# A change to a kernel

A Trainium2 kernel in raw Bass. Each change is traced through the code before it is run; then its result is given, and at the end why.

## The inputs

From the reference program:

~~~python
kernel_name = 'mk_cond_seq_d4_seqx_r4_dba1d1'
~~~

The reference program's inputs, by name, type and shape:

~~~text
x: float32 [16, 256, 256]
cond_1024: float32 [16, 256]
L0_cond_ln_g: float32 [256]
L0_cond_ln_b: float32 [256]
L0_cond_W1: float32 [256, 256]
L0_cond_b1: float32 [256]
L0_cond_W2: float32 [256, 8192]
L0_cond_b2: float32 [8192]
L1_cond_adaln_mamba_w: float32 [256, 768]
L1_cond_adaln_mamba_b: float32 [768]
L1_cond_adaln_mlp_w: float32 [256, 768]
L1_cond_adaln_mlp_b: float32 [768]
L1_cond_mlp_w1: float32 [256, 512]
L1_cond_mlp_w2: float32 [256, 512]
L1_cond_mlp_w3: float32 [512, 256]
L1_cond_fwd_in_w: float32 [256, 1024]
L1_cond_fwd_xproj_w: float32 [512, 640]
L1_cond_fwd_dt_bias: float32 [512]
L1_cond_fwd_A_log: float32 [512, 64]
L1_cond_fwd_D: float32 [512]
L1_cond_fwd_out_w: float32 [512, 256]
L1_cond_bwd_in_w: float32 [256, 1024]
L1_cond_bwd_xproj_w: float32 [512, 640]
L1_cond_bwd_dt_bias: float32 [512]
L1_cond_bwd_A_log: float32 [512, 64]
L1_cond_bwd_D: float32 [512]
L1_cond_bwd_out_w: float32 [512, 256]
L2_cond_W_mod: float32 [256, 1536]
L2_cond_b_mod: float32 [1536]
L2_cond_W_qkv: float32 [256, 3072]
L2_cond_W_out: float32 [1024, 256]
L2_cond_b_out: float32 [256]
L2_cond_W1: float32 [256, 1024]
L2_cond_b1: float32 [1024]
L2_cond_W2: float32 [1024, 256]
L2_cond_b2: float32 [256]
L3_cond_Wqkv: float32 [256, 768]
L3_cond_bqkv: float32 [768]
L3_cond_Wproj: float32 [256, 256]
L3_cond_bproj: float32 [256]
L3_cond_W1: float32 [256, 1024]
L3_cond_b1: float32 [1024]
L3_cond_W2: float32 [1024, 256]
L3_cond_b2: float32 [256]
L3_cond_Wt: float32 [256, 1536]
L3_cond_bt: float32 [1536]
L3_cond_g1: float32 [256]
L3_cond_be1: float32 [256]
L3_cond_g2: float32 [256]
L3_cond_be2: float32 [256]
~~~

## The kernel

This version passes the check below. Parts that the changes do not touch are left out, as marked.

~~~python
import numpy as np
from contextlib import ExitStack
import concourse.bass as bass
from concourse import mybir
F32 = mybir.dt.float32
BF16 = mybir.dt.bfloat16
ALU = mybir.AluOpType
ACT = mybir.ActivationFunctionType
AX = mybir.AxisListType
P = 128
NB, T, D = 16, 256, 256
PAIR = 2
UNITS = NB // PAIR
N = PAIR * T
FC = D // P
RANK = 8
DI = 2 * D
IC = DI // P
S = 64
PARTS = 3
# ... lines 21 to 23 left out
Q = 4
QR = P // Q
# ... lines 26 to 28 left out
PADH = 32
MLP = 1024
VEC = {}
def _columns():
    at = 0
# ... lines 34 to 41 left out
NVEC = _columns()
# ... lines 43 to 46 left out
NMOD = 36
def wait(eng, sem, value):
    if isinstance(value, int) and value <= 0:
        return
    eng.wait_ge(sem, value)
# ... lines 52 to 58 left out
def conditioning(nc, ctx, io, keep, scratch):
    sems = []
    GB = P // 4
    keep["az"] = ctx.enter_context(nc.sbuf_tensor("az", [P, 2 * IC, PARTS, PAIR, PAIR, S], BF16))
    with ExitStack() as c:
        def sb(name, shape, dt=F32):
            return c.enter_context(nc.sbuf_tensor(name, shape, dt))
# ... lines 66 to 70 left out
        ones, ident = sb("c_ones", [P, P]), sb("c_ident", [P, P])
# ... lines 72 to 77 left out
        sq = sb("c_sq", [P, FC, NB])
# ... lines 79 to 93 left out
        ones_set, pad_set, ident_set, mean_mm, xc_done, sq_done, var_mm, rstd_done, xn_done, hn_done = (
            sem(n) for n in ("ones", "pad", "ident", "mean", "xc", "sq", "var", "rstd", "xn", "hn"))
        ln_done, hid_mm, hid_done, sil_done, wa_mm, war_done, wat_mm, bb_mm, bb_done = (
# ... lines 97 to 100 left out
        with nc.Block() as block:
            @block.sync
            def _(sp):
# ... lines 104 to 113 left out
                at = 0
# ... lines 115 to 218 left out
            def _(dve):
# ... lines 220 to 257 left out
                for j in range(3):
                    dve.wait_ge(modt_mm, j + 1)
                    dve.tensor_tensor(
                        mod[:].rearrange("p (g j q) b -> p j g q b", g=3, j=3)[:, j],
                        pm[:, j, :].rearrange("p (q g w) -> p g q w", q=4, w=GB)[:, 0:3, :, 0:NB],
                        vec[:, mb:mb + NMOD].rearrange("p (g j q) -> p j g q", g=3, j=3)[:, j, :, :, None].to_broadcast(
                            [P, 3, 4, NB]), ALU.add).then_inc(mod_done, 1)
                dve.wait_ge(mod_done, 3)
                for name in ("m_sc", "p_sc", "a2_sc", "f2_sc", "a3_sc", "f3_sc"):
                    dve.tensor_scalar(mod[:, MOD[name]:MOD[name] + 2, :], mod[:, MOD[name]:MOD[name] + 2, :],
                                      1.0, None, ALU.add).then_inc(one_done, 1)
                dve.wait_ge(one_done, 6)
                k = 0
                for g, be, sc, sh in (("g1", "be1", "a3_sc", "a3_sh"), ("g2", "be2", "f3_sc", "f3_sh")):
                    for ch in range(FC):
                        dve.scalar_tensor_tensor(mod[:, MOD[sh] + ch, :], mod[:, MOD[sc] + ch, :],
                                                 vec[:, VEC[be][0] + ch:VEC[be][0] + ch + 1],
                                                 mod[:, MOD[sh] + ch, :], ALU.mult, ALU.add).then_inc(fold, 1)
                        dve.wait_ge(fold, k + 1)
                        dve.tensor_scalar(mod[:, MOD[sc] + ch, :], mod[:, MOD[sc] + ch, :],
                                          vec[:, VEC[g][0] + ch:VEC[g][0] + ch + 1], None, ALU.mult).then_inc(fold, 1)
                        k += 2
    release(nc, sems)
def prepare(nc, ctx, io, keep, scratch):
    sems = []
    with ExitStack() as c:
        def sb(name, shape, dt=F32):
            return c.enter_context(nc.sbuf_tensor("p_" + name, shape, dt))
# ... lines 286 to 288 left out
        vec, mod, wa = keep["vec"], keep["mod"], keep["wa"]
        ones = sb("ones", [P, P])
# ... lines 291 to 305 stand in the diff
        skip = sb("skip", [P, IC, N])
        pre = sb("pre", [P, IC, N])
        sp_ = sb("soft", [P, IC, N])
        dt_ = sb("dt", [P, IC, N])
        u = sb("u", [P, IC, N])
        dp = sb("dp", [P, IC, PARTS, N], BF16)
# ... lines 312 to 325 stand in the diff
            body(0, True, True)
            with eng.Fori(1, UNITS - 2) as i:
                body(i, True, True)
            body(UNITS - 2, True, False)
# ... lines 330 to 342 stand in the diff
                def reload(i):
                    wait(sp, s["x1_done"], i + 1)
                    load(i + 1)
                def store_gate(i, r):
                    n = 2 * i + r
                    wait(sp, s["sz_done"], IC * n + IC)
                    sp.dma_start(scratch["SZ"][r, i], sz[:]).then_inc(s["sz_out"], 16)
                    wait(sp, s["skip_done"], IC * n + IC)
                    sp.dma_start(scratch["SK"][r, i], skip[:]).then_inc(s["skip_out"], 16)
                def store_bc(i, r):
                    n = 2 * i + r
                    wait(sp, s["cs_done"], 2 * n + 2)
                    sp.dma_start(scratch["C2"][r, i], cs[:]).then_inc(s["cs_out"], 16)
                    wait(sp, s["bz2"], 2 * n + 2)
                    wait(sp, s["bz1"], 2 * n + 2)
                    for j in range(PARTS):
                        for m in range(PARTS):
                            sp.dma_start(scratch["B3"][r, i, m, j].rearrange("b c t f -> t (b c) f"),
                                         bz[:, m].rearrange("t k c s -> t k (c s)")).then_inc(s["bz_out"], 16)
                def store_dt(i, r):
                    wait(sp, s["dp2"], 2 * i + r + 1)
                    for m in range(IC):
                        sp.dma_start(scratch["D3"][r, m, i].rearrange("j b c d t -> d (j b c) t"),
                                     dp[:, m].rearrange("p j (k t) -> p (j k) t", t=TS)).then_inc(s["dp_out"], 16)
                def store_u(i, r):
                    wait(sp, s["up2"], 2 * i + r + 1)
                    for m in range(IC):
                        sp.dma_start(scratch["U3"][r, m, i].rearrange("j b c t d -> t (j b c) d"),
                                     up[:, :, :, m * P:(m + 1) * P].rearrange("p j k d -> p (j k) d")
                                     ).then_inc(s["up_out"], 16)
                load(0)
                for r in range(2):
# ... lines 375 to 382 stand in the diff
                for j in range(PARTS):
                    for m in range(PARTS):
                        for b in range(PAIR):
                            sp.dma_start(scratch["A3"][:, m, j, b].rearrange("n d f -> d n f"),
                                         keep["az"][:, :, m, b].rearrange("p n c s -> p n (c s)")).then_inc(s["a_out"], 16)
                def unit(i, more, reads):
                    if later(i):
                        store_dt(i - 1, 1)
                    store_gate(i, 0)
                    if later(i):
# ... lines 393 to 405 left out
                sp.wait_ge(s["x1_out"], 16 * UNITS)
# ... lines 407 to 413 left out
            def _(pool):
                pool.memset(ident[:], 0.0).then_inc(s["z1"], 1)
# ... lines 416 to 428 stand in the diff
                def low1(i):
# ... lines 430 to 473 stand in the diff
                        for k in range(FC):
                            mm = pe.matmul(g0[:, m, :], in_w[r][:, k, m * P:(m + 1) * P], h[r][:, k, :],
                                           start=(k == 0), stop=(k == FC - 1))
                    mm.then_inc(s["xs_mm"], 1)
                def to_z(i, r, columns):
                    n = 2 * i + r
                    for m in columns:
                        if m >= 2:
                            wait(pe, s["sz_done"], IC * n + m - 1)
                        elif r == 0:
# ... lines 484 to 489 stand in the diff
                            mm = pe.matmul(g1[:, m % 2, :], in_w[r][:, k, DI + m * P:DI + (m + 1) * P], h[r][:, k, :],
                                           start=(k == 0), stop=(k == FC - 1))
                        mm.then_inc(s["z_mm"], 1)
                def to_dt(i, r):
                    wait(pe, s["xs_done"], 2 * i + r + 1)
                    for m in range(IC):
                        for k in range(IC):
                            mm = pe.matmul(g0[:, m, :], xp_w[r][:, k, m * P:(m + 1) * P], xs[r][:, k, :],
                                           start=(k == 0), stop=(k == IC - 1))
                    mm.then_inc(s["dt_mm"], 1)
                def to_bc(i, r):
# ... lines 501 to 524 stand in the diff
                        mm = pe.transpose(g1[:, q % 2, m * P:(m + 1) * P], u[:, m, q * P:(q + 1) * P], ident[:])
                    mm.then_inc(s["ut_mm"], 1)
                pe.wait_ge(s["const"], 2)
                low1(0)
                up1(0)
                low2(0)
                up2(0)
                mean(0)
                var(0)
                pe.wait_ge(s["w_in"], 16 * 8)
# ... lines 535 to 540 stand in the diff
                        turn_u(i - 1, 1, 0)
                        turn_u(i - 1, 1, 1)
                    if more:
                        up1(i + 1)
                    if later(i):
                        turn_u(i - 1, 1, 2)
# ... lines 547 to 555 stand in the diff
                        up2(i + 1)
                    to_z(i, 1, range(2))
                    if more:
# ... lines 559 to 563 left out
                    turn_u(i, 0, 1)
                    to_dt(i, 1)
                    turn_u(i, 0, 2)
# ... lines 567 to 579 stand in the diff
                def square(i):
                    wait(act, s["xc_done"], i + 1)
                    act.activation(sq[:], xc[:], ACT.Square).then_inc(s["sq_done"], 1)
                def deviation(i):
                    wait(act, s["var_mm"], i + 1)
                    wait(act, s["xn_done"], i)
                    act.activation(rstd[:], ga[:, 1, :], ACT.Ln, bias=keep["eps"][:]).then_inc(s["ln_done"], 1)
                    wait(act, s["ln_done"], i + 1)
                    act.activation(rstd[:], rstd[:], ACT.Exp, scale=-0.5).then_inc(s["rstd_done"], 1)
                def silu_xs(i, r):
# ... lines 590 to 596 stand in the diff
                    n = 2 * i + r
                    for m in columns:
# ... lines 599 to 602 left out
                        act.activation(sz[:, m, :], g1[:, m % 2, :], ACT.Silu).then_inc(s["sz_done"], 1)
                def softplus(i, r):
                    n = 2 * i + r
                    wait(act, s["pre_done"], IC * n + IC)
                    wait(act, s["dt_done"], n)
                    wait(act, s["up2"], n)
                    act.activation(sp_[:], pre[:], ACT.Abs).then_inc(s["abs_done"], 1)
                    wait(act, s["abs_done"], n + 1)
# ... lines 611 to 626 stand in the diff
                def parts_dt(i, r):
                    n = 2 * i + r
                    wait(act, s["dt_done"], n + 1)
                    wait(act, s["dp_out"], 16 * IC * n)
                    act.copy(dp[:, :, 0, :], dt_[:]).then_inc(s["dp0"], 1)
                    wait(act, s["dres"], n + 1)
                    act.copy(dp[:, :, 1, :], pre[:]).then_inc(s["dp1"], 1)
                def first_u(i, r, q):
# ... lines 635 to 637 left out
                    wait(act, s["ut_mm"], 4 * n + q + 1)
                    act.copy(up[:, 0, q, :], g1[:, q % 2, :]).then_inc(s["up0"], 1)
                def second_u(i, r):
                    n = 2 * i + r
                    wait(act, s["ures"], 4 * n + 4)
                    act.copy(up[:, 1], sp_[:]).then_inc(s["up1"], 1)
                low(0, 1)
                gelu(0)
                low(0, 2)
                square(0)
# ... lines 648 to 653 stand in the diff
                        for q in range(4):
                            first_u(i - 1, 1, q)
                        parts_dt(i - 1, 1)
                    if more:
                        gelu(i + 1)
# ... lines 659 to 664 stand in the diff
                    parts_b(i, 0)
                    silu_xs(i, 1)
# ... lines 667 to 672 left out
                        deviation(i + 1)
                    for q in range(4):
# ... lines 675 to 682 stand in the diff
                second_u(UNITS - 1, 1)
            @block.vector
            def _(dve):
                dve.memset(ones[:], 1.0 / D).then_inc(s["const"], 1)
                def vectors(i):
                    wait(dve, s["low2_mm"], i)
                    wait(dve, s["h_done"], 4 * i)
                    dve.tensor_copy(keep["wab"][:].rearrange("p b q r k -> p b (q r k)"),
                                    wa[:, :, bass.ds(PAIR * i, PAIR)].rearrange("p m b -> p b m")).then_inc(s["vec_b"], 1)
                    dve.tensor_copy(keep["mb"][:], mod[:, :, bass.ds(PAIR * i, PAIR)].rearrange("p m b -> p b m")
                                    ).then_inc(s["vec_b"], 1)
                def residual(i):
                    wait(dve, s["up2_mm"], i + 1)
                    wait(dve, s["x1_out"], 16 * i)
                    dve.tensor_tensor(x1[:], x[:], ga[:], ALU.add).then_inc(s["x1_done"], 1)
                def centre(i):
                    wait(dve, s["mean_mm"], i + 1)
                    wait(dve, s["x1_done"], i + 1)
                    dve.tensor_tensor(xc[:], x1[:], ga[:, 0, None, :].to_broadcast([P, FC, N]),
                                      ALU.subtract).then_inc(s["xc_done"], 1)
                def scale(i):
                    wait(dve, s["rstd_done"], i + 1)
                    dve.tensor_tensor(xc[:], xc[:], rstd[:, None, :].to_broadcast([P, FC, N]),
                                      ALU.mult).then_inc(s["xn_done"], 1)
                    wait(dve, s["xn_done"], i + 1)
                    wait(dve, s["z_mm"], 2 * IC * i)
                    wait(dve, s["vec_b"], 2 * i + 2)
                    for k in range(FC):
                        for b in range(PAIR):
                            dve.tensor_scalar(h[0][:, k, b * T:(b + 1) * T], xc[:, k, b * T:(b + 1) * T],
                                              keep["mb"][:, b, MOD["m_sc"] + k:MOD["m_sc"] + k + 1],
                                              keep["mb"][:, b, MOD["m_sh"] + k:MOD["m_sh"] + k + 1],
                                              ALU.mult, ALU.add).then_inc(s["h_done"], 1)
                    wait(dve, s["h_done"], 4 * i + 4)
                    dve.tensor_copy(h[1][:].rearrange("p c (b t) -> p (c b) t", t=T)[:, :, ::-1],
                                    h[0][:].rearrange("p c (b t) -> p (c b) t", t=T)).then_inc(s["hr_done"], 1)
                def before_softplus(i, r):
                    n = 2 * i + r
                    wait(dve, s["dt_mm"], n + 1)
                    wait(dve, s["dp1"], n)
                    wait(dve, s["dp2"], n)
                    db = VEC[f"dtb{r}"][0]
                    for m in range(IC):
                        dve.tensor_scalar(pre[:, m, :], g0[:, m, :], vec[:, db + m:db + m + 1], None,
                                          ALU.add).then_inc(s["pre_done"], 1)
                def skipped(i, r):
                    n = 2 * i + r
                    wait(dve, s["skip_out"], 16 * n)
                    d0 = VEC[f"D{r}"][0]
                    for m in range(IC):
                        wait(dve, s["sz_done"], IC * n + m + 1)
                        dve.scalar_tensor_tensor(skip[:, m, :], xs[r][:, m, :], vec[:, d0 + m:d0 + m + 1],
                                                 sz[:, m, :], ALU.mult, ALU.mult).then_inc(s["skip_done"], 1)
                def to_dt(i, r):
# ... lines 737 to 743 stand in the diff
                    n = 2 * i + r
                    wait(dve, s["bc_mm"], n + 1)
                    wait(dve, s["cs_out"], 16 * n)
                    for b in range(PAIR):
                        dve.tensor_copy(cs[b * S:(b + 1) * S, :, b],
                                        g1[b * S:(b + 1) * S, 0, b * T:(b + 1) * T]).then_inc(s["cs_done"], 1)
                def remainders_b(i, r):
                    n = 2 * i + r
                    wait(dve, s["bz0"], 2 * n + 2)
                    wait(dve, s["bz1"], 2 * n)
                    wait(dve, s["bz2"], 2 * n)
# ... lines 755 to 761 stand in the diff
                    wait(dve, s["bres_done"], n + 1)
                    for b in range(PAIR):
                        dve.tensor_tensor(bz[:, 2, 2 * b:2 * b + 2, b, :], bres[:, 2 * b:2 * b + 2, :],
                                          bz[:, 1, 2 * b:2 * b + 2, b, :], ALU.subtract).then_inc(s["bz2"], 1)
                def remainders_dt(i, r):
                    n = 2 * i + r
                    wait(dve, s["dp0"], n + 1)
                    wait(dve, s["dt_done"], n + 1)
                    dve.tensor_tensor(pre[:], dt_[:], dp[:, :, 0, :], ALU.subtract).then_inc(s["dres"], 1)
                    wait(dve, s["dp1"], n + 1)
                    wait(dve, s["dres"], n + 1)
                    dve.tensor_tensor(dp[:, :, 2, :], pre[:], dp[:, :, 1, :], ALU.subtract).then_inc(s["dp2"], 1)
                def first_rest_u(i, r):
                    n = 2 * i + r
                    wait(dve, s["dt_done"], n + 1)
                    for q in range(4):
                        wait(dve, s["up0"], 4 * n + q + 1)
                        dve.tensor_tensor(sp_[:, q, :], g1[:, q % 2, :], up[:, 0, q, :], ALU.subtract).then_inc(s["ures"], 1)
                def second_rest_u(i, r):
                    n = 2 * i + r
                    wait(dve, s["up1"], n + 1)
                    wait(dve, s["ures"], 4 * n + 4)
                    dve.tensor_tensor(up[:, 2], sp_[:], up[:, 1], ALU.subtract).then_inc(s["up2"], 1)
                vectors(0)
                dve.memset(bz[:], 0.0).then_inc(s["z2"], 1)
# ... lines 787 to 792 left out
                def unit(i, more, reads):
                    if later(i):
                        first_rest_u(i - 1, 1)
                        remainders_dt(i - 1, 1)
                        second_rest_u(i - 1, 1)
                    before_softplus(i, 0)
                    skipped(i, 0)
                    take_c(i, 0)
                    to_dt(i, 0)
                    remainders_b(i, 0)
                    if more:
                        residual(i + 1)
                    remainders_dt(i, 0)
# ... lines 806 to 810 left out
                    if reads:
                        vectors(i + 2)
                    first_rest_u(i, 0)
                    before_softplus(i, 1)
                    second_rest_u(i, 0)
                    take_c(i, 1)
                    to_dt(i, 1)
                    remainders_b(i, 1)
                units(dve, unit)
                first_rest_u(UNITS - 1, 1)
                remainders_dt(UNITS - 1, 1)
                second_rest_u(UNITS - 1, 1)
    release(nc, sems)
def scan(nc, ctx, io, keep, scratch):
    TB = TS
    NT = T // TB
    FG = 1024 // TB
    STEPS = P // FG
    TQ = TB // Q
    STRIDE = 2
    HALVES = STEPS // STRIDE
    RING = 3
# ... lines 833 to 840 left out
    with ExitStack() as c:
        def sb(name, shape, dt=F32):
            return c.enter_context(nc.sbuf_tensor("s_" + name, shape, dt))
# ... lines 844 to 856 left out
        ident = sb("ident", [P, P])
        one = sb("one", [P, 1])
# ... lines 859 to 861 left out
        py = [c.enter_context(nc.psum_tensor(f"s_py{e}", [P, 512], F32)) for e in range(2)]
# ... lines 863 to 888 left out
        with nc.Block() as block:
            @block.sync
            def _(sp):
                def of_unit(n):
                    return (n // (IC * UNITS)) * UNITS + n % UNITS
                def rows(tile, q):
# ... lines 895 to 953 left out
            def _(pe):
# ... lines 955 to 1000 left out
                def sequence(n, first, last, z):
                    for e in range(NT):
                        k = NT * n + e
                        more = not (last and e == NT - 1)
                        for j in range(STEPS):
# ... lines 1006 to 1009 left out
                            elif more:
                                to, at = ahead(n, e, 1)
# ... lines 1012 to 1029 left out
            def _(act):
# ... lines 1031 to 1049 left out
                def sequence(n, first, last, z):
                    for e in range(NT):
                        k = NT * n + e
                        for j in range(STEPS):
# ... lines 1054 to 1058 left out
                            at = j // STRIDE
# ... lines 1060 to 1073 left out
            def _(pool):
# ... lines 1075 to 1091 left out
                def carry(n, e, z):
                    k = NT * n + e
                    to, before = (z + e) % HB, (z + e - 1) % HB
                    for g in range(2):
                        rows = slice(P // 2 * g, P // 2 * (g + 1))
# ... lines 1097 to 1110 left out
            def _(dve):
# ... lines 1112 to 1115 left out
                def sequence(n, first, last, z):
                    for e in range(NT):
# ... lines 1118 to 1120 left out
                        for j in range(HALVES):
# ... lines 1122 to 1124 left out
                            rows = slice(STRIDE * FG * j, STRIDE * FG * (j + 1))
# ... lines 1126 to 1130 left out
class Jobs:
# ... lines 1132 to 1137 left out
        self.per = {e: sum(n for _, r, n in jobs if r == e) for e in "va"}
# ... lines 1139 to 1146 left out
    def before(self, i, name):
        k = self.names.index(name) - self.ring
        at = i if k >= 0 else i - 1
        return self.reader[k], self.start[self.reader[k]] + at * self.per[self.reader[k]] + self.upto[k]
def finish_scan(nc, ctx, io, keep, scratch):
    sems = []
    with ExitStack() as c:
        def sb(name, shape, dt=F32):
            return c.enter_context(nc.sbuf_tensor("f_" + name, shape, dt))
# ... lines 1156 to 1164 left out
        ones = sb("ones", [P, P])
# ... lines 1166 to 1171 left out
        xc, sq, h, xo = (sb(n, [P, FC, N]) for n in ("xc", "sq", "h", "xo"))
# ... lines 1173 to 1188 left out
        with nc.Block() as block:
# ... lines 1190 to 1315 left out
            def _(dve):
# ... lines 1317 to 1331 left out
                def residual(n, e, m):
# ... lines 1333 to 1336 left out
                    for b in range(PAIR):
                        cols = slice(b * T, (b + 1) * T)
# ... lines 1339 to 1348 left out
                def scale(n, e, last):
# ... lines 1350 to 1354 left out
                    for m in range(FC):
                        for b in range(PAIR):
                            cols = slice(b * T, (b + 1) * T)
# ... lines 1358 to 1360 left out
                def product(i, m):
                    wait(dve, s["back_mm"], back.made(i, f"l{m}"))
                    wait(dve, s["back_a"], back.taken(i, f"g{m}"))
                    dve.tensor_tensor(prod[:, m, :], ps[:, back.bank(f"l{m}"), :], gate[:, m, :], ALU.mult
                                      ).then_inc(s["back_v"], 1)
                def last_residual(i, e, m):
# ... lines 1367 to 1369 left out
                    for b in range(PAIR):
                        cols = slice(b * T, (b + 1) * T)
# ... lines 1372 to 1413 left out
def transformer(nc, ctx, io, keep, scratch, layer, x_from, x_to):
    HR, dh = (DH2, DH2) if layer == 2 else (DH3, DH3)
    HT = P // HR
    MT = H // HT
    VW = H * HR
    HALF = P // 2
# ... lines 1420 to 1428 left out
    RING, SR, TR = 6, 4, 4
# ... lines 1430 to 1433 left out
    with ExitStack() as c:
        def sb(name, shape, dt=F32):
            return c.enter_context(nc.sbuf_tensor(f"t{layer}_" + name, shape, dt))
# ... lines 1437 to 1444 left out
        ones, ident = sb("ones", [P, P]), sb("ident", [P, P])
# ... lines 1446 to 1449 left out
        x1h, q1h, x2h, q2h = (sb(n, [P, N]) for n in ("x1h", "q1h", "x2h", "q2h"))
# ... lines 1451 to 1455 left out
        rows_of = sb("rows", [P, PT])
# ... lines 1457 to 1485 left out
        with nc.Block() as block:
            @block.sync
            def _(sp):
# ... lines 1489 to 1491 left out
                def unpadded():
                    sp.dma_start(hid[:, 0:6, :].rearrange("p (c n) m -> p c (n m)", c=FC),
                                 io["Wqkv3"].rearrange("(c p) m -> p c m", p=P)).then_inc(s["wqkv_in"], 16)
                    for a in range(2):
                        for j in range(4):
                            to = slice(HALF * a + HR * j, HALF * a + HR * (j + 1))
                            of, at = slice(PADH * j, PADH * j + HR), VEC["bq3"][0] + a
# ... lines 1499 to 1533 left out
            def _(pool):
# ... lines 1535 to 1540 left out
                    pool.tensor_tensor(x1h[:], x[e][:, 0, :], x[e][:, 1, :], ALU.add).then_inc(s["x1h"], 1)
# ... lines 1542 to 1551 left out
                def slot(i, e, more, after):
                    for n in range(HEADS):
                        at = n % RING
# ... lines 1555 to 1566 left out
            def _(pe):
# ... lines 1568 to 1573 left out
                def project(n, some):
                    for name in qkv.names[some]:
                        e, value = qkv.before(n, name)
                        wait(pe, s["qkv_" + e], value)
                        for k in range(FC):
# ... lines 1579 to 1585 left out
                            else:
                                at = ("qk".index(name[0]) * MT + int(name[1:])) * P
# ... lines 1588 to 1598 left out
                def scores(i, p):
                    wait(pe, s["exp"], i * HEADS + 2 * p + 2 - SR)
                    b, tile, v = p // PT // MT, p // PT % MT, p % PT
                    for e in range(2):
                        for g in range(2):
                            n, rows = 2 * p + g, slice(HALF * g, HALF * (g + 1))
# ... lines 1605 to 1709 left out
            def _(act):
# ... lines 1711 to 1752 left out
                def slot(i, e, more, after):
                    for n in range(HEADS + 2 * TURN):
                        if n < HEADS:
                            at = n % RING
# ... lines 1757 to 1782 left out
            def _(dve):
# ... lines 1784 to 1808 left out
                def modulate(h, vectors, name, done):
                    for m in range(FC):
                        for b in range(PAIR):
                            cols = slice(b * T, (b + 1) * T)
# ... lines 1813 to 1833 left out
                def residual(i, e, gate, what, m, bias, dst, source, done):
                    wait(dve, s["job_mm"], jobs.made(i, f"{what}{m}"))
                    for b in range(PAIR):
                        cols = slice(b * T, (b + 1) * T)
# ... lines 1838 to 1855 left out
                    dve.tensor_scalar(rows_of[:], rows_of[:], SCALE, None, ALU.mult).then_inc(s["rows"], 1)
# ... lines 1857 to 1870 left out
                def slot(i, e, more, after):
# ... lines 1872 to 1874 left out
                    for n in range(HEADS + 2 * PV + 2):
                        if NORM <= n < HEADS + NORM:
                            m = n - NORM
                            wait(dve, s["exp"], i * HEADS + m + 1)
                            at = m % RING
# ... lines 1880 to 1936 left out
def program(nc, io, out):
    def dram(name, shape, dt=F32):
        return nc.dram_tensor(name, shape, dt, kind="Internal").ap()
# ... lines 1940 to 1944 left out
    scratch = {
# ... lines 1946 to 1957 left out
    with ExitStack() as ctx:
        def sb(name, shape, dt=F32):
            return ctx.enter_context(nc.sbuf_tensor(name, shape, dt))
        keep = {"vec": sb("vec", [P, NVEC]), "mod": sb("mod", [P, NMOD, NB]), "wa": sb("wa", [P, 32, NB]),
                "eps": sb("eps", [P, 1]), "mb": sb("mb", [P, PAIR, NMOD]),
                "wab": sb("wab", [P, PAIR, 2, RANK, FC])}
# ... lines 1964 to 2009 left out
def kernel(**inputs):
# ... lines 2011 to 2015 left out
    io = {n[3:]: nc.dram_tensor(n, v.shape, mybir.dt.from_np(v.dtype), kind="ExternalInput").ap()
# ... lines 2017 to 2022 left out
~~~

## The check

Each version is built for the chip and then run in the instruction-level simulator with its race detector on. The run must end, and the outputs must be finite and agree with the reference within bounds. A version can fail by a data race, a semaphore race, a deadlock, NaN or inf, wrong values, a read of memory that it has not written, or a refusal by the build. The simulator fills memory that was never written with NaN and refuses most reads of bytes that still belong to an earlier tile.

## Change 1, to the kernel above

~~~diff
--- before.py
+++ after.py
@@ -291,15 +291,16 @@
         ident = sb("ident", [P, P])
         in_w = [sb(f"in_w{r}", [P, FC, 2 * DI]) for r in range(2)]
         xp_w = [sb(f"xp_w{r}", [P, IC, DI + 2 * S]) for r in range(2)]
-        cdup = [sb(f"cdup{r}", [P, IC, 2, S]) for r in range(2)]
+        cb_w = [sb(f"cb_w{r}", [P, IC, 2, S]) for r in range(2)]
         x = sb("x", [P, FC, N])
-        bb = sb("bb", [RANK, 2, PAIR, D])
-        lows = sb("low", [RANK, 2, N])
+        bb = sb("bb", [QR + RANK, 2, D])
+        lows = sb("low", [QR + RANK, 2, T])
         g = sb("g", [P, FC, N])
         x1 = sb("x1", [P, FC, N])
         xc = sb("xc", [P, FC, N])
         sq = sb("sq", [P, FC, N])
         rstd = sb("rstd", [P, N])
+        x1h, sqh = sb("x1h", [P, N]), sb("sqh", [P, N])
         h = [sb(f"h{r}", [P, FC, N]) for r in range(2)]
         xs = [sb(f"xs{r}", [P, IC, N]) for r in range(2)]
         sz = sb("sz", [P, IC, N])
@@ -312,14 +313,15 @@
         up = sb("up", [P, PARTS, 4, DI], BF16)
         bz = sb("bz", [P, PARTS, 4, PAIR, S], BF16)
         bres = sb("bres", [P, 4, S])
+        brow = sb("brow", [P, T])
         cs = sb("cs", [P, T, PAIR])
         g0 = c.enter_context(nc.psum_tensor("p_g0", [P, 4, 512], F32))
         g1 = c.enter_context(nc.psum_tensor("p_g1", [P, 2, 512], F32))
         ga = c.enter_context(nc.psum_tensor("p_ga", [P, 2, 512], F32))
         names = ("w_in x_in bb_in const z1 z2 low1_mm low1_done up1_mm gelu_done low2_mm low2_done up2_mm "
-                 "x1_done x1_out mean_mm xc_done sq_done var_mm ln_done rstd_done xn_done h_done hr_done "
+                 "x1_done x1_out x1h mean_mm xc_done sq_done sqh var_mm ln_done rstd_done xn_done h_done hr_done "
                  "xs_mm xs_done z_mm sz_done skip_done dt_mm pre_done abs_done soft_e soft_done dt_done u_done "
-                 "vec_b dp0 dres dp1 dp2 ut_mm up0 ures up1 up2 bc_mm bz0 bres_done bz1 bz2 cs_done "
+                 "vec_b dp0 dres dp1 dp2 ut_mm up0 ures up1 up2 bc_mm brow_done bt_mm bz0 bres_done bz1 bz2 cs_done "
                  "sz_out skip_out dp_out up_out bz_out cs_out a_out").split()
         s = {n: sem(n) for n in names}
         def units(eng, body):
@@ -330,13 +332,18 @@
             body(UNITS - 1, False, False)
         def later(i):
             return not (isinstance(i, int) and i == 0)
+        def turned_b(b):
+            return g1[:, 1, 0:2 * P].rearrange("p (k e s) -> p e k s", e=2, s=S)[:, 1 - b]
+        def rank(b):
+            return slice(QR * b, QR * b + RANK)
         with nc.Block() as block:
             @block.sync
             def _(sp):
                 def load(i):
                     sp.dma_start(x[:], io["xT"][i]).then_inc(s["x_in"], 16)
-                    sp.dma_start(bb[:], scratch["BB"].rearrange("q r (i b) d -> i r q (b d)", b=PAIR)[i]
-                                 ).then_inc(s["bb_in"], 16)
+                    for b in range(PAIR):
+                        sp.dma_start(bb[rank(b)], scratch["BB"].rearrange("q r (i b) d -> b i r q d", b=PAIR)[b, i]
+                                     ).then_inc(s["bb_in"], 16)
                 def front(i):
                     wait(sp, s["x1_done"], i + 1)
                     sp.dma_start(scratch["X1"][i], x1[:]).then_inc(s["x1_out"], 16)
@@ -375,8 +382,8 @@
                     sp.dma_start(in_w[r][:], io["in_w"][r].rearrange("(c p) m -> p c m", p=P)).then_inc(s["w_in"], 16)
                     sp.dma_start(xp_w[r][:], io["xproj_w"][r].rearrange("(c p) m -> p c m", p=P)).then_inc(s["w_in"], 16)
                     for e in range(2):
-                        sp.dma_start(cdup[r][:, :, e, :],
-                                     io["xproj_w"][r][:, DI + S:DI + 2 * S].rearrange("(c p) m -> p c m", p=P)
+                        at = DI + S * (1 - e)
+                        sp.dma_start(cb_w[r][:, :, e, :], io["xproj_w"][r][:, at:at + S].rearrange("(c p) m -> p c m", p=P)
                                      ).then_inc(s["w_in"], 16)
                 front(0)
                 reload(0)
@@ -416,13 +423,26 @@
                 pool.wait_ge(s["z1"], 1)
                 pool.affine_select(out=ident[:], in_=ident[:], compare_op=ALU.not_equal, fill=1.0, base=0,
                                    pattern=[[-1, P]], channel_multiplier=1).then_inc(s["const"], 1)
+                def product(i, r):
+                    n = 2 * i + r
+                    wait(pool, s["dt_done"], n + 1)
+                    wait(pool, s["xs_done"], n + 1)
+                    wait(pool, s["ut_mm"], 4 * n)
+                    for b in range(PAIR):
+                        cols = slice(b * T, (b + 1) * T)
+                        pool.tensor_tensor(u[:, :, cols], dt_[:, :, cols], xs[r][:, :, cols], ALU.mult
+                                           ).then_inc(s["u_done"], 1)
+                def halves(i):
+                    wait(pool, s["x1_done"], i + 1)
+                    pool.tensor_tensor(x1h[:], x1[:, 0, :], x1[:, 1, :], ALU.add).then_inc(s["x1h"], 1)
+                    wait(pool, s["sq_done"], i + 1)
+                    pool.tensor_tensor(sqh[:], sq[:, 0, :], sq[:, 1, :], ALU.add).then_inc(s["sqh"], 1)
+                halves(0)
                 def unit(i, more, reads):
-                    for r in range(2):
-                        n = 2 * i + r
-                        wait(pool, s["dt_done"], n + 1)
-                        wait(pool, s["xs_done"], n + 1)
-                        wait(pool, s["ut_mm"], 4 * n)
-                        pool.tensor_tensor(u[:], dt_[:], xs[r][:], ALU.mult).then_inc(s["u_done"], 1)
+                    product(i, 0)
+                    if more:
+                        halves(i + 1)
+                    product(i, 1)
                 units(pool, unit)
             @block.tensor
             def _(pe):
@@ -430,44 +450,40 @@
                     pe.wait_ge(s["x_in"], 16 * i + 16)
                     wait(pe, s["vec_b"], 2 * i + 2)
                     wait(pe, s["xc_done"], i)
-                    for b in range(PAIR):
-                        for k in range(FC):
-                            mm = pe.matmul(ga[0:RANK, 0, b * T:(b + 1) * T], keep["wab"][:, b, 0, :, k],
+                    for k in range(FC):
+                        for b in range(PAIR):
+                            mm = pe.matmul(ga[rank(b), 0, 0:T], keep["wab"][:, b, 0, :, k],
                                            x[:, k, b * T:(b + 1) * T], start=(k == 0), stop=(k == FC - 1))
                     mm.then_inc(s["low1_mm"], 1)
                 def up1(i):
-                    pe.wait_ge(s["bb_in"], 16 * i + 16)
-                    wait(pe, s["low1_done"], i + 1)
+                    pe.wait_ge(s["bb_in"], 32 * i + 32)
+                    wait(pe, s["low1_done"], 2 * i + 2)
                     wait(pe, s["ln_done"], i)
                     for m in range(FC):
                         for b in range(PAIR):
-                            mm = pe.matmul(ga[:, m, b * T:(b + 1) * T], bb[:, 0, b, m * P:(m + 1) * P],
-                                           lows[:, 0, b * T:(b + 1) * T], start=True, stop=True)
+                            mm = pe.matmul(ga[:, m, b * T:(b + 1) * T], bb[rank(b), 0, m * P:(m + 1) * P],
+                                           lows[rank(b), 0, :], start=True, stop=True)
                     mm.then_inc(s["up1_mm"], 1)
                 def low2(i):
                     wait(pe, s["gelu_done"], i + 1)
-                    for b in range(PAIR):
-                        for k in range(FC):
-                            mm = pe.matmul(ga[0:RANK, 0, b * T:(b + 1) * T], keep["wab"][:, b, 1, :, k],
+                    for k in range(FC):
+                        for b in range(PAIR):
+                            mm = pe.matmul(ga[rank(b), 0, 0:T], keep["wab"][:, b, 1, :, k],
                                            g[:, k, b * T:(b + 1) * T], start=(k == 0), stop=(k == FC - 1))
                     mm.then_inc(s["low2_mm"], 1)
                 def up2(i):
-                    wait(pe, s["low2_done"], i + 1)
+                    wait(pe, s["low2_done"], 2 * i + 2)
                     for m in range(FC):
                         for b in range(PAIR):
-                            mm = pe.matmul(ga[:, m, b * T:(b + 1) * T], bb[:, 1, b, m * P:(m + 1) * P],
-                                           lows[:, 1, b * T:(b + 1) * T], start=True, stop=True)
+                            mm = pe.matmul(ga[:, m, b * T:(b + 1) * T], bb[rank(b), 1, m * P:(m + 1) * P],
+                                           lows[rank(b), 1, :], start=True, stop=True)
                     mm.then_inc(s["up2_mm"], 1)
                 def mean(i):
-                    wait(pe, s["x1_done"], i + 1)
-                    for k in range(FC):
-                        mm = pe.matmul(ga[:, 0, :], ones[:], x1[:, k, :], start=(k == 0), stop=(k == FC - 1))
-                    mm.then_inc(s["mean_mm"], 1)
+                    wait(pe, s["x1h"], i + 1)
+                    pe.matmul(ga[:, 0, :], ones[:], x1h[:], start=True, stop=True).then_inc(s["mean_mm"], 1)
                 def var(i):
-                    wait(pe, s["sq_done"], i + 1)
-                    for k in range(FC):
-                        mm = pe.matmul(ga[:, 1, :], ones[:], sq[:, k, :], start=(k == 0), stop=(k == FC - 1))
-                    mm.then_inc(s["var_mm"], 1)
+                    wait(pe, s["sqh"], i + 1)
+                    pe.matmul(ga[:, 1, :], ones[:], sqh[:], start=True, stop=True).then_inc(s["var_mm"], 1)
                 def to_xs(i, r):
                     wait(pe, s["pre_done"], IC * (2 * i + r))
                     for m in range(IC):
@@ -484,6 +500,7 @@
                             wait(pe, s["ures"], 4 * n - 1 + m)
                         elif m == 0:
                             wait(pe, s["cs_done"], 2 * n)
+                            wait(pe, s["brow_done"], 2 * n)
                         else:
                             wait(pe, s["bres_done"], n)
                         for k in range(FC):
@@ -501,24 +518,28 @@
                     n = 2 * i + r
                     wait(pe, s["sz_done"], IC * n + IC)
                     wait(pe, s["ures"], 4 * n)
-                    for k in range(IC):
-                        pe.matmul(g1[:, 0, :], cdup[r][:, k, :, :].rearrange("p e s -> p (e s)"), xs[r][:, k, :],
-                                  start=(k == 0), stop=(k == IC - 1))
-                    for q in range(4):
+                    for b in range(PAIR):
                         for k in range(IC):
-                            mm = pe.matmul(g1[:, 1, q * S:(q + 1) * S], xs[r][:, k, q * P:(q + 1) * P],
-                                           xp_w[r][:, k, DI:DI + S], start=(k == 0), stop=(k == IC - 1))
+                            w = xp_w[r][:, k, DI:DI + 2 * S] if b else cb_w[r][:, k, :, :].rearrange("p e s -> p (e s)")
+                            mm = pe.matmul(g1[:, 0, b * T:(b + 1) * T], w, xs[r][:, k, b * T:(b + 1) * T],
+                                           start=(k == 0), stop=(k == IC - 1))
                     mm.then_inc(s["bc_mm"], 1)
+                def turn_b(i, r):
+                    wait(pe, s["brow_done"], 2 * (2 * i + r) + 2)
+                    for q in range(2):
+                        mm = pe.transpose(g1[:, 1, q * P:(q + 1) * P], brow[:, q * P:(q + 1) * P], ident[:])
+                    mm.then_inc(s["bt_mm"], 1)
                 def turn_u(i, r, q):
                     n = 2 * i + r
-                    if q == 0:
-                        wait(pe, s["u_done"], n + 1)
+                    if q % 2 == 0:
+                        wait(pe, s["u_done"], 2 * n + q // 2 + 1)
                     if q >= 2:
                         wait(pe, s["ures"], 4 * n + q - 1)
                     elif r == 0:
                         wait(pe, s["sz_done"], IC * (n + 1) + 3 + q)
                     elif q == 0:
                         wait(pe, s["cs_done"], 2 * n + 2)
+                        wait(pe, s["brow_done"], 2 * n + 2)
                     else:
                         wait(pe, s["bres_done"], n + 1)
                     for m in range(IC):
@@ -535,6 +556,8 @@
                 def unit(i, more, reads):
                     wait(pe, s["h_done"], 4 * i + 4)
                     to_xs(i, 0)
+                    if later(i):
+                        turn_b(i - 1, 1)
                     if more:
                         low1(i + 1)
                     if later(i):
@@ -547,9 +570,10 @@
                         turn_u(i - 1, 1, 3)
                     to_dt(i, 0)
                     to_z(i, 0, range(IC))
+                    to_bc(i, 0)
                     if more:
                         low2(i + 1)
-                    to_bc(i, 0)
+                    turn_b(i, 0)
                     wait(pe, s["hr_done"], i + 1)
                     to_xs(i, 1)
                     if more:
@@ -567,13 +591,15 @@
                     turn_u(i, 0, 3)
                     to_bc(i, 1)
                 units(pe, unit)
+                turn_b(UNITS - 1, 1)
                 for q in range(4):
                     turn_u(UNITS - 1, 1, q)
             @block.scalar
             def _(act):
                 def low(i, k):
                     wait(act, s[f"low{k}_mm"], i + 1)
-                    act.copy(lows[:, k - 1, :], ga[0:RANK, 0, :]).then_inc(s[f"low{k}_done"], 1)
+                    for b in range(PAIR):
+                        act.copy(lows[rank(b), k - 1, :], ga[rank(b), 0, 0:T]).then_inc(s[f"low{k}_done"], 1)
                 def gelu(i):
                     wait(act, s["up1_mm"], i + 1)
                     act.activation(g[:], ga[:], ACT.Gelu).then_inc(s["gelu_done"], 1)
@@ -590,7 +616,7 @@
                     n = 2 * i + r
                     wait(act, s["xs_mm"], n + 1)
                     wait(act, s["bc_mm"], n - 1)
-                    wait(act, s["u_done"], n - 1)
+                    wait(act, s["u_done"], 2 * n - 2)
                     wait(act, s["skip_done"], IC * (n - 1))
                     act.activation(xs[r][:], g0[:], ACT.Silu).then_inc(s["xs_done"], 1)
                 def silu_z(i, r, columns):
@@ -611,16 +637,21 @@
                     act.activation(sp_[:], sp_[:], ACT.Exp, scale=-1.0).then_inc(s["soft_e"], 1)
                     wait(act, s["soft_e"], n + 1)
                     act.activation(sp_[:], sp_[:], ACT.Ln, bias=1.0).then_inc(s["soft_done"], 1)
+                def rows_b(i, r):
+                    n = 2 * i + r
+                    wait(act, s["bc_mm"], n + 1)
+                    wait(act, s["bt_mm"], n)
+                    for b in range(PAIR):
+                        rows = slice(S * (1 - b), S * (2 - b))
+                        act.copy(brow[rows], g1[rows, 0, b * T:(b + 1) * T]).then_inc(s["brow_done"], 1)
                 def parts_b(i, r):
                     n = 2 * i + r
-                    wait(act, s["bc_mm"], n + 1)
+                    wait(act, s["bt_mm"], n + 1)
                     wait(act, s["bz_out"], 16 * PARTS * PARTS * n)
                     if isinstance(n, int) and n == 0:
                         act.wait_ge(s["z2"], 2)
                     for b in range(PAIR):
-                        act.copy(bz[:, 0, 2 * b:2 * b + 2, b, :],
-                                 g1[:, 1, 2 * b * S:(2 * b + 2) * S].rearrange("p (k s) -> p k s", s=S)
-                                 ).then_inc(s["bz0"], 1)
+                        act.copy(bz[:, 0, 2 * b:2 * b + 2, b, :], turned_b(b)).then_inc(s["bz0"], 1)
                     wait(act, s["bres_done"], n + 1)
                     for b in range(PAIR):
                         act.copy(bz[:, 1, 2 * b:2 * b + 2, b, :], bres[:, 2 * b:2 * b + 2, :]).then_inc(s["bz1"], 1)
@@ -648,6 +679,8 @@
                 deviation(0)
                 def unit(i, more, reads):
                     silu_xs(i, 0)
+                    if later(i):
+                        parts_b(i - 1, 1)
                     if more:
                         low(i + 1, 1)
                     if later(i):
@@ -659,6 +692,7 @@
                     if later(i):
                         second_u(i - 1, 1)
                     silu_z(i, 0, range(IC))
+                    rows_b(i, 0)
                     if more:
                         low(i + 1, 2)
                     softplus(i, 0)
@@ -675,8 +709,9 @@
                         first_u(i, 0, q)
                     second_u(i, 0)
                     softplus(i, 1)
-                    parts_b(i, 1)
+                    rows_b(i, 1)
                 units(act, unit)
+                parts_b(UNITS - 1, 1)
                 for q in range(4):
                     first_u(UNITS - 1, 1, q)
                 parts_dt(UNITS - 1, 1)
@@ -737,7 +772,7 @@
                     n = 2 * i + r
                     wait(dve, s["soft_done"], n + 1)
                     wait(dve, s["pre_done"], IC * n + IC)
-                    wait(dve, s["u_done"], n)
+                    wait(dve, s["u_done"], 2 * n)
                     wait(dve, s["dp0"], n)
                     dve.scalar_tensor_tensor(dt_[:], pre[:], 0.0, sp_[:], ALU.max, ALU.add).then_inc(s["dt_done"], 1)
                 def take_c(i, r):
@@ -755,7 +790,7 @@
                     for b in range(PAIR):
                         bres_op = dve.tensor_tensor(
                             bres[:, 2 * b:2 * b + 2, :],
-                            g1[:, 1, 2 * b * S:(2 * b + 2) * S].rearrange("p (k s) -> p k s", s=S),
+                            turned_b(b),
                             bz[:, 0, 2 * b:2 * b + 2, b, :], ALU.subtract)
                     bres_op.then_inc(s["bres_done"], 1)
                     wait(dve, s["bz1"], 2 * n + 2)
~~~

### Trace

1. Hunks in order.
- Buffers: `cdup` becomes `cb_w`; `bb` [40,2,256], `lows` [40,2,256]; new `x1h`, `sqh` [128,512], `brow` [128,256].
- New semaphores `x1h`, `sqh`, `brow_done`, `bt_mm`; helpers `turned_b`, `rank` (partitions 0:8, 32:40).
- SP `load`: two `bb` DMAs, `bb_in` +32 per unit; `cb_w` holds C then B.
- Pool: `product` split per b (`u_done` +2); `halves` adds chunks into `x1h`, `sqh`.
- PE: `low1/2` write `ga[rank(b),0,0:T]`; `up1/2` read operands at `rank(b)`; `mean/var` single matmuls; `to_z`, `turn_u` gain `brow_done` waits; `to_bc` writes only `g1[:,0]`; new `turn_b` into `g1[:,1]`; unit order changed.
- ACT: `low` two copies; `u_done` wait doubled; new `rows_b`; `parts_b` waits `bt_mm`; `parts_b(i,1)` moves to the next unit.
- DVE: `u_done` wait doubled; `remainders_b` reads `turned_b(b)`. DVE order is unchanged.

2. Doubled counts. `bb_in` 32i+32, `low*_done` 2i+2, `u_done` 2n-2 and 2n match two increments each. `turn_u` waits 2n+1 at q=0 and 2n+2 at q=2; q=0,1 cover columns 0:256 (b=0), q=2,3 columns 256:512 (b=1). Consistent. Both `bb` DMAs share `bb_in`, and the wait is for the full 32.

3. `low1/low2`: two groups interleave in `ga` bank 0, at partitions 0:8 and 32:40, quadrants 0 and 1. The Trainium skill, "PSUM — Partial Sum Buffer", states that groups in different quadrants of one bank are independent, so the second `start` does not clear the first group's bits. The values are right.

4. `up1/up2`: b=0 uses operands at partitions 0:8 (row tile 0), b=1 at 32:40 (row tile 32). Both write `ga[:, m, ...]`, the same bank m, all 128 partitions, columns 0:256 and 256:512, issued back to back with no wait between them. The same page says different row tiles may not access one bank at once, that software must order them, and that such writes, of one tiling mode into one bank and quadrant, raise the collision error. Before the change both had operands at 0:8, one row tile. No line between the two matmuls in `up1` closes this. `up1(0)` sits in the PE prologue, directly after `low1(0)`, so this is reached on every schedule and very early.

5. Deadlock from moving `parts_b(i,1)`? DVE `remainders_b(i,1)` at the end of unit i waits `bz0 >= 2n+2`, made by ACT `parts_b(i,1)` in unit i+1 after `silu_xs(i+1,0)`. That needs `xs_mm`, hence PE `to_xs(i+1,0)`, which waits `h_done >= 4i+8` and `pre_done >= 4(2i+2)`. `before_softplus(i,1)` precedes `remainders_b(i,1)`. `scale(i+1)` is in left-out lines 806 to 810, which by position precede it. `silu_xs` waits `bc_mm` n-1, `u_done` 2n-2, `skip_done` 4(n-1): all for (i,0). `turn_b(i,1)` waits `brow_done >= 2n+2` from `rows_b(i,1)` at the end of ACT unit i, which needs `bc_mm` from the end of PE unit i. With i=0: n=1, brow_done 4, bt_mm 2, bz0 4. `parts_b` then waits `bres_done` 2, made inside `remainders_b(0,1)`. The chain has no cycle on the printed lines.

6. r=0 chain, unit 0. PE: `to_z(0,0)`, `to_bc(0,0)` (waits `sz_done` 4), `low2(1)`, `turn_b(0,0)`. ACT: `gelu(1)`, `silu_z`, `rows_b(0,0)` (`bc_mm` 1), `low(1,2)`, `softplus`, `parts_b(0,0)` (`bt_mm` 1). Each wait is met by an earlier step of the other engine. Last trip: `turn_b(7,1)` waits `brow_done` 32, 16 calls times 2; the tail `parts_b(7,1)` precedes `first_u`, and `turn_u(7,1,1)` waits `bres_done` 16, reached. Closed.

7. Pool order: `product(i,0)`, `halves(i+1)`, `product(i,1)`. DVE `to_dt(i,0)` precedes `residual(i+1)`; `sq_done` i+2 needs `mean(i+1)`, which needs `x1h`, written before the `sq_done` wait. `to_dt(i,1)` waits `u_done` 2n, from `product(i,0)`, which lies before `halves`. Of Pool's work, the wait in `turn_u(i,0,0)` names only that too. No cycle is visible, though part of the PE order is left out.

8. `x1h` and `sqh` reuse. The `x1h` write for i+1 waits `x1_done` i+2; `residual(i+1)` follows `up2_mm`, issued on PE after `mean(i)`; matmuls complete in order, so the read is finished. `sqh` follows `mean(i+1)`, after `var(i)`. Overwriting `x1` in `residual(i+1)` comes after `mean(i)`, which waited on `x1h`. `square(i+1)` follows `deviation(i)` and so `var_mm`, which waited on `sqh`. Closed.

9. `g1` bank 0: `take_c` on DVE and `rows_b` on ACT both wait only `bc_mm >= n+1`. b=0: DVE reads partitions 0:64, ACT rows 64:128. b=1: DVE reads 64:128 at columns 256:512, ACT reads 0:64 at columns 256:512. In step they use different quadrants, but nothing orders them: DVE's b=0 read (0:64) can overlap ACT's b=1 read (0:64), and DVE's b=1 can overlap ACT's b=0 (64:128). The same PSUM page states that a ScalarE read with a VectorE read in one bank and quadrant collides, even at disjoint columns. `take_c` also waits `cs_out`, `rows_b` waits `bt_mm` n; neither names the other. Before the change ACT read bank 1 only. This pair is open from n=0.

10. `g1` bank 1: `turn_b(i,r)` overwrites it after `brow_done`, behind `to_bc`, which waited `sz_done` 4n+4 and `ures` 4n. For r=1, `to_bc(i,1)` waits `ures` 4n, all of `turn_u(i,0,*)` drained. DVE reads `turned_b` after `bz0`, ACT's reads being done. `rows_b` waits `bt_mm` n before rewriting `brow`. Next writers wait `bres_done` or `brow_done`. Closed.

11. Layout. For b=0 the weight is [C|B], so B lands at rows 64:128; for b=1 [B|C] gives B at 0:64, C at 64:128, as `take_c` reads. `brow` rows 64:128 hold b=0; after transposing, e=1 is b=0, matching `[:, 1 - b]`. All 128 rows of `brow` are written before `turn_b`. `bb` and `lows` are read only at `rank(b)`. Values agree.

12. Space. `bb` 4096 to 2048 bytes, `lows` 4096 to 2048, plus 4096 and 1024 new: net +1 KiB. The total cannot be formed. Pool operands are all SBUF; fp32 transposes into fp32 PSUM are legal.

13. Weighing. Counts, layout and the moved `parts_b` close. Two PSUM conflicts stay open: the row-tile pair in `up1(0)`, met first and on every schedule, and the ACT/DVE reads of `g1` bank 0 from n=0, unordered by any semaphore. Whether the detector flags these two forms is not shown by the printed lines; both are bank conflicts by the hardware rule. A build refusal of the row-tile pair is the lesser alternative. The forecast is a PSUM bank conflict.

Verdict before the run: it fails with a data race (chance of passing: 35 in 100).

### Result

The version failed with a data race.

~~~text
PsumBankConflict: PSUM bank conflict (core 0): PE WRITE(p_ga) and the earlier PE WRITE(p_ga) both use PSUM bank 6, partitions 0-31, and nothing orders them: the earlier instruction is PE instruction #83 and engine PE is only synchronized with PE instructions through #82. PSUM collision: two Tensor Engine matmuls from different row tiles (stationary operands at SBUF partitions 0 and 32, tiling mode 32x128) write the same PSUM bank quadrant (partitions 0-127 and 0-127) without ordering. The PE array runs different row tiles of one tiling mode concurrently; on trn2 this is NRT error 1004 (PSUM_COLLISION) at 4 or more fp32 columns per matmul and silently wrong sums at 1-2 columns.
Prior Instruction I-841 :  PE Matmult wait:S[p_low1_done]>=2 out=[dt.float32@p_ga_set:[[1024, 128], [1, 256]]] in=[dt.float32@p_low_set:[[512, 8], [1, 256]], dt.float32@p_bb_set:[[512, 8], [1, 128]]] start_tensor_calc=True stop_tensor_calc=True tile_size=(32, 128) tile_position=(0, 0) 
Current Instruction I-842 :  PE Matmult out=[dt.float32@p_ga_set+256:[[1024, 128], [1, 256]]] in=[dt.float32@p_low_set+16384:[[512, 8], [1, 256]], dt.float32@p_bb_set+16384:[[512, 8], [1, 128]]] start_tensor_calc=True stop_tensor_calc=True tile_size=(32, 128) tile_position=(32, 0) 
~~~

## Trying a fix

Step 4 found it: I-841 and I-842 are `up1(0)`'s b=0 and b=1 matmuls at m=0, PE instruction #83 and its successor, row tiles 0 and 32, both in bank 6. `up2` repeats it. Each row tile needs its own bank. Step 9's unordered reads also need ordering.

~~~diff
--- before.py
+++ after.py
@@ -462,5 +462,5 @@
                     for m in range(FC):
                         for b in range(PAIR):
-                            mm = pe.matmul(ga[:, m, b * T:(b + 1) * T], bb[rank(b), 0, m * P:(m + 1) * P],
+                            mm = pe.matmul(ga[:, b, m * T:(m + 1) * T], bb[rank(b), 0, m * P:(m + 1) * P],
                                            lows[rank(b), 0, :], start=True, stop=True)
                     mm.then_inc(s["up1_mm"], 1)
@@ -476,5 +476,5 @@
                     for m in range(FC):
                         for b in range(PAIR):
-                            mm = pe.matmul(ga[:, m, b * T:(b + 1) * T], bb[rank(b), 1, m * P:(m + 1) * P],
+                            mm = pe.matmul(ga[:, b, m * T:(m + 1) * T], bb[rank(b), 1, m * P:(m + 1) * P],
                                            lows[rank(b), 1, :], start=True, stop=True)
                     mm.then_inc(s["up2_mm"], 1)
@@ -603,5 +603,6 @@
                 def gelu(i):
                     wait(act, s["up1_mm"], i + 1)
-                    act.activation(g[:], ga[:], ACT.Gelu).then_inc(s["gelu_done"], 1)
+                    act.activation(g[:].rearrange("p m (b t) -> p m b t", b=PAIR),
+                                   ga[:].rearrange("p b (m t) -> p m b t", m=FC), ACT.Gelu).then_inc(s["gelu_done"], 1)
                 def square(i):
                     wait(act, s["xc_done"], i + 1)
@@ -730,5 +731,7 @@
                     wait(dve, s["up2_mm"], i + 1)
                     wait(dve, s["x1_out"], 16 * i)
-                    dve.tensor_tensor(x1[:], x[:], ga[:], ALU.add).then_inc(s["x1_done"], 1)
+                    dve.tensor_tensor(x1[:].rearrange("p m (b t) -> p m b t", b=PAIR),
+                                      x[:].rearrange("p m (b t) -> p m b t", b=PAIR),
+                                      ga[:].rearrange("p b (m t) -> p m b t", m=FC), ALU.add).then_inc(s["x1_done"], 1)
                 def centre(i):
                     wait(dve, s["mean_mm"], i + 1)
@@ -780,4 +783,5 @@
                     wait(dve, s["bc_mm"], n + 1)
                     wait(dve, s["cs_out"], 16 * n)
+                    wait(dve, s["brow_done"], 2 * n + 2)
                     for b in range(PAIR):
                         dve.tensor_copy(cs[b * S:(b + 1) * S, :, b],
~~~

Bank b of `ga` now receives only row tile 32*b in `up1` and `up2`, and `gelu` and `residual` restore the m, b, t order. `take_c` starts after both `rows_b` copies, so the bank 0 reads of `g1` are ordered. No buffer grows. The risks are the views' dimensions and a cycle through the added wait; on the printed lines `rows_b` needs only earlier DVE work. Left-out PE and DVE lines remain the chief doubt. Chance of passing: 82 in 100.

The patched version passed the check.

The pass confirms the bank layout, the four-dimensional views and the absence of a deadlock; no chip ran it. It cures the row-tile fault. "Each row tile needs its own bank" is too strong: a semaphore between the two would also do. The `brow_done` wait was not tested alone. It gives up the harmless overlap of `take_c` and `rows_b` in different quadrants. That `rows_b` needs only earlier DVE work rested partly on left-out lines.

## Why change 1 failed

The rule comes from the message and from the Trainium skill, "PSUM — Partial Sum Buffer": different row tiles of one tiling mode must not write the same quadrant of one bank at once, disjoint columns or not, and software must order them. In the earlier kernel `bb` and `lows` started at partition 0 for both values of b, so both matmuls used one row tile. At 256 columns per matmul a chip would raise status 1004, by page and message.

The trace in hindsight. Step 4 decided it, and it holds. One sentence of step 9 is false as written: before the change ACT did not read bank 1 only, since `silu_z` and `first_u` read both banks of `g1`; the statement holds only for the output of `to_bc`. The result settles step 13's doubts for the row-tile pair: the detector flags it and the build does not refuse it. Step 9's ScalarE/VectorE pair on `g1` bank 0 was not reported, and no run shows whether it would be; the patched version orders it with the `brow_done` wait in `take_c`. Step 5 rested on left-out lines for the place of `scale(i+1)`, step 7 on a partly left-out PE order.

To carry over. When a change moves small-K matmul operands to a new start partition such as 32, check whether matmuls of different row tiles write the same quadrant of one PSUM bank with nothing ordering them; disjoint columns do not separate them, a different bank or a semaphore does.
